# A change to a kernel

A Trainium2 kernel in raw Bass. Each change is traced through the code before it is run; then its result is given, and at the end why.

## The inputs

From the reference program:

~~~python
kernel_name = 'mk_gps_d1_gnn_r64_01d85c'
~~~

The reference program's inputs, by name, type and shape:

~~~text
x: float32 [50000, 256]
src: int32 [12500]
dst: int32 [12500]
edge_attr_64: float32 [12500, 64]
edge_weight: float32 [12500]
node_type_100: int32 [50000]
L0_gnn_embed_table: float32 [100, 256]
L0_gnn_W_dist: float32 [64, 256]
L0_gnn_b_dist: float32 [256]
L0_gnn_W_comb: float32 [512, 256]
L0_gnn_b_comb: float32 [256]
L0_mix_t: float32 [4]
L0_mix_w_qkv: float32 [256, 384]
L0_mix_mem_kv: float32 [2, 4, 32, 4]
L0_mix_w_out: float32 [128, 256]
L0_mix_b_out: float32 [256]
L0_mix_g_out: float32 [256]
L0_mix_g_pre: float32 [256]
L0_ffn_attention_mask: float32 [8, 1, 1, 64]
L0_ffn_wr: float32 [256, 1]
L0_ffn_br: float32 [1]
L0_ffn_w1: float32 [256, 1024]
L0_ffn_b1: float32 [1024]
L0_ffn_w2: float32 [1024, 256]
L0_ffn_b2: float32 [256]
~~~

## The kernel

This version passes the check below. Parts that the changes do not touch are left out, as marked.

~~~python
from contextlib import ExitStack
import numpy as np
import concourse.bass as bass
# ... lines 4 to 9 stand in the diff
AX = mybir.AxisListType
P = 128
J = 4
BLOCK = P * J
# ... lines 14 to 20 left out
        self.i, self.base = i, base
# ... lines 22 to 31 left out
    def ring(self, k):
        return self.base % k
    def within(self, count):
        return self.i is not None or 0 <= self.base < count
# ... lines 36 to 45 left out
def graph_layer(nc, a, out):
    x_d = a["x"]
    N, C = x_d.shape
    E = a["src"].shape[0]
# ... lines 50 to 55 left out
    FF = a["L0_ffn_w1"].shape[1]
    NB = -(-N // BLOCK)
    COLS = NB * J
    TAIL = (N - (NB - 1) * BLOCK) // J
    NT = -(-E // P)
    assert C == 2 * P and HID == P and N % J == 0 and 0 < TAIL < P and NT == NB and NB % 2 == 0
    FULL_LANES, LAST_LANE = E // NT, E % NT
    K_SEL = N // 2 - 1
# ... lines 64 to 67 left out
    FK = FF // P
    REL = J + 1
    HI_LO = ((0, 0), (1, 0), (0, 1))
    ctx = ExitStack()
    with ctx:
        def sb(name, shape, dt=F32):
            return ctx.enter_context(nc.sbuf_tensor(name, shape, dt))
        def sem(name):
            return ctx.enter_context(nc.semaphore(name))
# ... lines 77 to 87 stand in the diff
        wk_s = sb("wk_s", [P, 2, 2, P], BF16)
        wq_s = sb("wq_s", [P, 2, 2, P], BF16)
        wc_s = sb("wc_s", [P, 2, 2, C], BF16)
        w1_s = sb("w1_s", [P, 2, 2, FF], BF16)
        w2_s = sb("w2_s", [P, 2, FK, C], BF16)
        wv_f = sb("wv_f", [P, 2, P])
# ... lines 94 to 96 left out
        bias_b = sb("bias_b", [P, 3, C], BF16)
# ... lines 98 to 103 left out
        mem_v = sb("mem_v", [P, MEM])
        g_f = sb("g_f", [P, C])
        inv_sd = sb("inv_sd", [P, COLS])
        inv_rms = sb("inv_rms", [P, COLS])
        shift = sb("shift", [P, COLS])
        agg_row = sb("agg_row", [P, COLS], I32)
# ... lines 110 to 116 stand in the diff
            def __init__(self):
# ... lines 118 to 124 stand in the diff
                if dt != F32:
                    v = v.bitcast(dt)
                names = " ".join(f"d{k}" for k in range(len(dims)))
                kw = {f"d{k}": dims[k] for k in range(len(dims))}
                return v.rearrange(f"p ({names}) -> p {names}", **kw) if len(dims) > 1 else v
        la = Layout()
# ... lines 131 to 133 left out
        e_t = la(2, BLOCK)
# ... lines 135 to 139 left out
        run_max = la(4)
        neg_max = la(4)
        blk_max = la(4)
        decay = la(4)
        row_sum = la(4)
# ... lines 145 to 149 left out
        dst_p = la(NT)
        dst_c = la(NT)
        ei = la(3, NT, dt=I32)
        cut = la(NT)
        cut2 = la(NT)
        hot_p = la(2, P, dt=BF16)
        hot_c = la(2, COLS, dt=BF16)
        zero = la(C)
        count = la(COLS)
# ... lines 159 to 174 left out
        msg_t = la(2, C)
        contrib = la(2, C)
        st_qkv = la(2, 3 * P)
# ... lines 178 to 184 stand in the diff
        acc_t = la(2, P)
        mem_e = la(MEM)
        mem_t = la(2, P)
# ... lines 188 to 207 left out
        powb_in = lb(2, 2, J)
        powb_out = lb(2, 2, J)
        idx_b = lb(4, J, dt=I32)
# ... lines 211 to 216 stand in the diff
        t_rank = lt(COLS)
        t_rk = lt(3, NB)
        t_ri = lt(3, COLS, dt=I32)
        t_lane = lt(COLS)
        t_rel = lt(COLS)
        t_first = lt(NB)
# ... lines 223 to 230 stand in the diff
        part_t = lt(REL, P)
        first_c = lt(1)
        place = lt(REL, LISTED)
        pad_far = lt(LISTED)
# ... lines 235 to 247 left out
        psum = [ctx.enter_context(nc.psum_tensor(f"bank{k}", [P, 512], F32)) for k in range(8)]
        constants_ready = sem("constants_ready")
        pool_init = sem("pool_init")
        dve_init = sem("dve_init")
        weights_in = sem("weights_in")
# ... lines 253 to 258 stand in the diff
        hot_ready = sem("hot_ready")
        hot_used = sem("hot_used")
        counted = sem("counted")
# ... lines 262 to 275 left out
        keys_ready = sem("keys_ready")
        max_step = sem("max_step")
        exp_ready = sem("exp_ready")
        et_ready = sem("et_ready")
# ... lines 280 to 294 left out
        merged = sem("merged")
        merged_t = sem("merged_t")
# ... lines 297 to 329 left out
        ln_step = sem("ln_step")
        o_ready = sem("o_ready")
        o_stored = [sem(f"o_stored{k}") for k in range(2)]
# ... lines 333 to 338 stand in the diff
        hotl_ready = sem("hotl_ready")
        hotl_used = sem("hotl_used")
        part_ready = sem("part_ready")
# ... lines 342 to 361 left out
        def wait(eng, s, value):
            if isinstance(value, int):
                if value > 0:
                    eng.wait_ge(s, value)
            else:
                if eng is nc.gpsimd:
                    eng.reg_mov(pool_count, value)
                    eng.wait_ge(constants_ready, 1)
                    eng.wait_ge(s, pool_count)
                else:
                    eng.wait_ge(s, value)
                    eng.wait_ge(constants_ready, 1)
        def rows_of(s, count=NB):
            return TAIL if s.is_last(count) else P
# ... lines 376 to 383 left out
        N_WEIGHTS = 21
        block = ctx.enter_context(nc.Block())
        @block.sync
        def _(sp):
            def load(dst, src, spread=False):
                sp.dma_start(dst, src, allow_slow_non_contiguous=spread).then_inc(weights_in, 16)
            sp.wait_ge(pool_init, 5)
            n_full = FULL_LANES * NT
            for k, name in enumerate(("dst", "src")):
                sp.dma_start(ends[0:FULL_LANES, k], a[name][0:n_full].rearrange("(p t) -> p t", t=NT)).then_inc(edges_in, 16)
                sp.dma_start(ends[FULL_LANES:FULL_LANES + 1, k, 0:LAST_LANE], a[name][n_full:E].rearrange("(p t) -> p t", p=1)).then_inc(edges_in, 16)
            sp.dma_start(cut[0:FULL_LANES, :], a["edge_weight"][0:n_full].rearrange("(p t) -> p t", t=NT)).then_inc(edges_in, 16)
            sp.dma_start(cut[FULL_LANES:FULL_LANES + 1, 0:LAST_LANE], a["edge_weight"][n_full:E].rearrange("(p t) -> p t", p=1)).then_inc(edges_in, 16)
# ... lines 397 to 417 left out
            sp.dma_start(agg_tab.rearrange("(p r) c -> p r c", p=P), zero.unsqueeze(1).to_broadcast([P, TABLE // P, C])).then_inc(table_zeroed, 16)
            sp.wait_ge(slots_ready, 1)
            sp.dma_start(slot_tab.rearrange("(b p j) o -> p b (j o)", p=P, j=J), slot_i.rearrange("p (b j) -> p b j", j=J)).then_inc(slots_stored, 16)
            def load_a(s):
                if s.within(NB):
                    wait(sp, normed, (s - 3).n)
                    sp.dma_start(x_r[0:rows_of(s), s.ring(4)], x_block(x_d, s)).then_inc(x_in[s.ring(4)], 16)
            run_steps(sp, 0, NB - 1, *LOOP_A, load_a)
            sp.wait_ge(stage_a_done, 1)
            def traffic_b(s):
                ld, st = s + 3, s - 6
                if ld.within(NB):
                    wait(sp, u_ready, (ld - 3).n)
                    sp.dma_start(x_r[0:rows_of(ld), ld.ring(4)], x_block(x_d, ld)).then_inc(xb_in[ld.ring(4)], 16)
                if st.within(NB):
                    wait(sp, o_ready, (st + 1).n)
                    sp.dma_start(x_block(out, st), o_b[0:rows_of(st), st.ring(2)]).then_inc(o_stored[st.ring(2)], 16)
# ... lines 435 to 438 left out
        def _(pool):
            g = nc.gpsimd
            g.iota(ends[:, 0], pattern=[[0, NT]], base=N, channel_multiplier=0).then_inc(pool_init, 1)
            g.memset(cut, 0.0).then_inc(pool_init, 1)
            g.iota(ends[:, 1], pattern=[[0, NT]], base=0, channel_multiplier=0).then_inc(pool_init, 1)
# ... lines 444 to 449 stand in the diff
            g.memset(ones_b[:], 1.0)
            g.memset(ones[:], 1.0).then_inc(constants_ready, 1)
            pool.wait_ge(constants_ready, 1)
            g.affine_select(out=ident[:], in_=ones[:], compare_op=ALU.is_equal, fill=0.0, base=0, pattern=[[-1, P]], channel_multiplier=1)
            g.affine_select(out=before[:], in_=ones[:], compare_op=ALU.is_gt, fill=0.0, base=0, pattern=[[1, P]], channel_multiplier=-1)
            g.affine_select(out=earlier[:], in_=ones[:], compare_op=ALU.is_gt, fill=0.0, base=0, pattern=[[-1, P]], channel_multiplier=1)
            g.affine_select(out=same_head[:].rearrange("p (h d) -> p h d", d=DH), in_=ones[:].rearrange("p (h d) -> p h d", d=DH),
                            compare_op=ALU.is_ge, fill=0.0, base=0, pattern=[[-DH, HEADS], [0, DH]], channel_multiplier=1).then_inc(constants_ready, 1)
# ... lines 458 to 463 stand in the diff
                nxt = s + 2
                if nxt.ring(2) == 0 and nxt.within(NB):
                    k = nxt.ring(4) // 2
# ... lines 467 to 469 left out
                if t.within(NT):
# ... lines 471 to 474 left out
                    g.indirect_dma_start(kind_c[:, k:k + 1], None, a["node_type_100"].rearrange("(n o) -> n o", o=1),
                                         bass.IndirectOffsetOnAxis(ap=end_c[:, k, 1:2], axis=0), bounds_check=N - 1, oob_is_err=False).then_inc(kinds_in[k], 16)
                    g.indirect_dma_start(slot_c[:, k:k + 1], None, slot_tab,
                                         bass.IndirectOffsetOnAxis(ap=end_c[:, k, 0:1], axis=0), bounds_check=NB * BLOCK - 1, oob_is_err=False).then_inc(slots_in[k], 16)
                t = s + 1
                if t.within(NT):
# ... lines 481 to 483 left out
                    g.indirect_dma_start(emb[:, k], None, a["L0_gnn_embed_table"],
                                         bass.IndirectOffsetOnAxis(ap=kind_c[:, k:k + 1], axis=0), bounds_check=SPECIES - 1, oob_is_err=False).then_inc(emb_in[k], 16)
# ... lines 486 to 492 left out
            pool.wait_ge(added, 16 * NT)
            pool.wait_ge(stage_a_done, 1)
            def step_b(s):
# ... lines 496 to 511 left out
                if t.within(NB):
# ... lines 513 to 516 left out
                    g.tensor_tensor(v, v, q_inv[0:n, k].unsqueeze(2).to_broadcast([n, 16, DH]), ALU.mult).then_inc(q_scaled, 1)
# ... lines 518 to 546 left out
                pool.wait_ge(scattered[k], 16 * J * len(range(k, NC, 4)))
        @block.scalar
        def _(act):
# ... lines 550 to 555 stand in the diff
                    n = rows_of(b)
                    wait(act, et_ready, b.n + 1)
                    wait(act, sums_ready, (b - 1).n)
                    sc.copy(e_n[0:n, b.ring(2)], psum[3][0:n, :]).then_inc(en_ready, 1)
                if s.within(NB):
                    n = rows_of(s)
                    wait(act, xt_ready, s.n + 1)
                    wait(act, keys_ready, (s - 1).n)
                    for k in range(2):
                        ins = sc.copy(xs_a[:, s.ring(2), 0, k].rearrange("p (j r) -> p j r", j=J)[:, :, 0:n],
                                      psum[k][:].rearrange("p (j r) -> p j r", j=J)[:, :, 0:n])
                    ins.then_inc(xhi_ready, 1)
                t = s
                if t.within(NT):
# ... lines 570 to 588 stand in the diff
                    pr = pair[:, k4 // 2]
                    wait(act, scale_step, b.of(5, 2) + 5)
                    wait(act, x_in[k4], b.of(16, 4) + 16)
                    wait(act, sums_ready, (b - 3).n)
# ... lines 593 to 598 stand in the diff
                    wait(act, added, (t - 1).of(16, 1))
                    sc.copy(contrib[:, t.ring(2)], psum[6][:, C:2 * C]).then_inc(contrib_ready, 1)
            run_steps(act, -1, NB + 1, *LOOP_A, step_a)
            act.wait_ge(g_step, 2)
            sc.activation(mem_e, mem_k[:], ACT.Exp, bias=neg_max[:, (NB - 1) % 4:(NB - 1) % 4 + 1], accum_out=small[:, 8:9]).then_inc(g_act, 1)
            def step_b(s):
                b = s - 3
                if b.within(NB):
# ... lines 607 to 609 left out
                    sc.copy(q_t[:, b.ring(2)].rearrange("p (j r) -> p j r", j=J)[:, :, 0:n], psum[3][:].rearrange("p (j r) -> p j r", j=J)[:, :, 0:n]).then_inc(qt_ready, 1)
# ... lines 611 to 628 left out
                if b.within(NB):
                    n, k = rows_of(b), b.ring(2)
                    wait(act, qmax_step, 2 * b.n + 2)
                    for j in range(J):
                        col = b.n * J + j
                        ins = sc.activation(q_e[0:n, k, j * P:(j + 1) * P], q_e[0:n, k, j * P:(j + 1) * P], ACT.Exp,
                                            scale=inv_rms[0:n, bass.ds(col, 1)])
                    ins.then_inc(q_exp, 1)
                b = s - 3
                if b.within(NB):
                    n = rows_of(b)
                    wait(act, mix_ready, b.n + 1)
                    for j in range(J):
                        ins = sc.activation(sq_junk[0:n, j], psum[6 + j // 2][0:n, j % 2 * C:(j % 2 + 1) * C], ACT.Square,
                                            accum_out=sumsq[0:n, b.ring(4), j:j + 1])
# ... lines 644 to 653 left out
            def step_c(s):
                if s.within(NC):
                    for m in range(FK):
                        wait(act, h_ps, s.of(FK, 1) + m + 1)
                        wait(act, h_lo, s.of(FK, 1) + m - 3)
                        sc.activation(h_f[:, m % 4], psum[2 + m % 4][:], ACT.Gelu_apprx_tanh, bias=b1_c[:, m:m + 1]).then_inc(h_act, 1)
# ... lines 660 to 668 left out
        def _(dve):
            v = nc.vector
            def split(parts, whole, done=None):
                v.tensor_copy(parts[0], whole).then_inc(dve_init, 1)
                split.count += 1
                dve.wait_ge(dve_init, split.count)
                ins = v.tensor_tensor(parts[1], whole, parts[0], ALU.subtract)
                return ins
            split.count = 0
            def chain(ins):
                ins.then_inc(dve_init, 1)
                split.count += 1
                dve.wait_ge(dve_init, split.count)
            def ranks(mask, rank_out, tmp, turn):
                m3 = mask.rearrange("p (b j) -> p b j", j=J)
                r3 = rank_out.rearrange("p (b j) -> p b j", j=J)
                v.tensor_reduce(tmp[:, 0], m3, AX.X, ALU.add).then_inc(rank_in, 1)
                dve.wait_ge(rank_sums, turn)
                v.tensor_tensor_scan(tmp[:, 1], ones[:, 0:1].to_broadcast([P, NB]), psum[5][:, 0:NB], 0.0, ALU.mult, ALU.add).then_inc(rank_step, 1)
                dve.wait_ge(rank_step, 6 * turn - 5)
                v.tensor_tensor(tmp[:, 2], tmp[:, 1], psum[5][:, 0:NB], ALU.subtract).then_inc(rank_step, 1)
# ... lines 690 to 711 left out
            v.tensor_scalar(cut2, cut2, float(np.pi) / 2, None, ALU.add).then_inc(angle_ready, 1)
# ... lines 713 to 715 left out
            chain(v.tensor_tensor(ei[:, 1], ei[:, 1], ei[:, 2], ALU.bitwise_or))
            v.tensor_copy(dst_f, ends[:, 0])
            v.tensor_copy(dst_p, ei[:, 0])
            chain(v.tensor_copy(dst_c, ei[:, 1]))
# ... lines 720 to 727 stand in the diff
                for k in range(2):
                    hot(i * 2 + (2 + k), k, i * 2 + (1 + k))
            dve.wait_ge(counted, 1)
            chain(v.tensor_scalar(touched, psum[7][:, 0:COLS], 0.5, None, ALU.is_gt))
            ranks(touched, rank, rk, 1)
            chain(v.tensor_scalar(count, rank, FAR, None, ALU.subtract))
            chain(v.tensor_tensor(count, count, touched, ALU.mult))
# ... lines 735 to 767 stand in the diff
                    kb = b.ring(4)
                    wait(dve, exp_ready, b.n + 1)
                    wait(dve, sums_ready, b.n + 1)
                    wait(dve, acc_step, b.n)
                    v.scalar_tensor_tensor(denom, denom, decay[:, kb:kb + 1], row_sum[:, kb:kb + 1], ALU.mult, ALU.add)
                    v.scalar_tensor_tensor(acc, acc, decay[:, kb:kb + 1], psum[4][:, 0:C], ALU.mult, ALU.add).then_inc(acc_step, 1)
                b = s - 1
                if b.within(NB):
                    w, kb = rows_of(b) * J, b.ring(4)
                    wait(dve, keys_ready, b.n + 1)
                    v.tensor_reduce(blk_max[:, kb:kb + 1], psum[2][:, 0:w], AX.X, ALU.max).then_inc(max_step, 1)
                t = s + 1
                if t.within(NT):
# ... lines 781 to 784 left out
                    v.tensor_scalar(diag[:, k], ident[:], dst_f[:, bass.ds(t.n, 1)], None, ALU.mult).then_inc(edge_cols, 1)
                if (s - 1).within(NB):
                    wait(dve, max_step, 3 * (s - 1).n + 1)
                    p_ = (kb - 1) % 4
                    v.tensor_tensor(run_max[:, kb:kb + 1], blk_max[:, kb:kb + 1], run_max[:, p_:p_ + 1], ALU.max).then_inc(max_step, 1)
                t = s + 3
                if t.within(NT):
                    wait(dve, kinds_in[t.ring(4)], t.of(16, 4))
                    wait(dve, slots_in[t.ring(4)], t.of(16, 4))
                    v.tensor_copy(end_c[:, t.ring(4)], ends[:, :, bass.ds(t.n, 1)].rearrange("p a o -> p (a o)")).then_inc(ends_ready, 1)
                if (s - 1).within(NB):
                    wait(dve, max_step, 3 * (s - 1).n + 2)
                    v.tensor_scalar(neg_max[:, kb:kb + 1], run_max[:, kb:kb + 1], -1.0, None, ALU.mult).then_inc(max_step, 1)
                b = s + 1
                first = b.ring(2) == 0 and b.within(NB)
                if first:
                    k, at, cols = b.ring(4) // 2, b.of(5, 2), bass.ds(b.n * J, 2 * J)
# ... lines 802 to 808 left out
                    wait(dve, scale_step, at + 3)
# ... lines 810 to 813 left out
                if stats:
                    kq, at = q.ring(4) // 2, q.of(5, 2)
# ... lines 816 to 832 left out
                if stats:
                    wait(dve, stats_step, at + 1)
# ... lines 835 to 840 left out
                if edges:
                    wait(dve, dst_row, t.n + 1)
                    wait(dve, merged, (t - 1).n)
                    v.tensor_scalar(equal[:, k], psum[7][:, 0:P], dst_f[:, bass.ds(t.n, 1)], None, ALU.is_equal).then_inc(equal_ready, 1)
                if stats:
                    wait(dve, stats_step, at + 2)
                    v.scalar_tensor_tensor(pq[:, 3], pq[:, 1], 0.25, pq[:, 1], ALU.mult, ALU.mult).then_inc(stats_step, 1)
                if edges:
                    wait(dve, slots_in[k4], t.of(16, 4) + 16)
                    v.tensor_tensor(lead[:, k, 1:2], spare_row[:], slot_c[:, k4:k4 + 1], ALU.subtract).then_inc(lead_step, 1)
                    wait(dve, equal_ready, t.n + 1)
                    v.tensor_tensor_reduce(junk_p, equal[:, k], earlier[:], 1.0, 0.0, ALU.mult, ALU.add, lead[:, k, 0:1]).then_inc(lead_step, 1)
                if stats:
                    wait(dve, stats_step, at + 3)
# ... lines 855 to 858 left out
                if stats:
                    wait(dve, stats_step, at + 4)
# ... lines 861 to 865 left out
                if stats:
                    wait(dve, stats_step, at + 5)
                    v.reciprocal(pq[:, 5], pow_in[:, kq, 0]).then_inc(scale_step, 1)
                if edges:
                    wait(dve, filter_ready, t.n + 1)
                    wait(dve, emb_in[k4], t.of(16, 4) + 16)
                    v.scalar_tensor_tensor(msg[:, k], psum[5][:, 0:C], cut2[:, bass.ds(t.n, 1)], emb[:, k4], ALU.mult, ALU.mult).then_inc(msg_ready, 1)
                if stats:
                    wait(dve, scale_step, at + 1)
                    v.tensor_tensor(pq[:, 6], pq[:, 5], pq[:, 4], ALU.mult).then_inc(scale_step, 1)
                if stats:
                    wait(dve, scale_step, at + 2)
# ... lines 878 to 900 left out
            v.tensor_copy(small[:, 5:6], small[:, 4:5]).then_inc(stage_a_done, 1)
            def step_b(s):
                b = s + 2
                if b.within(NB):
                    k = b.ring(4)
                    wait(dve, s_ready, (b - 3).n)
                    v.tensor_copy(idx_b[:, k], agg_row[:, bass.ds(b.n * J, J)]).then_inc(idx_ready, 1)
# ... lines 908 to 943 left out
                if b.within(NB):
# ... lines 945 to 947 left out
                    v.tensor_reduce(q_max[0:n, k], q4, AX.X, ALU.max).then_inc(qmax_step, 1)
                    wait(dve, qmax_step, 2 * b.n + 1)
                    wait(dve, qt_ps, (b - 1).n)
                    v.tensor_tensor(q_e[0:n, k].rearrange("p (h d) -> p h d", d=DH), q4, q_max[0:n, k].unsqueeze(2).to_broadcast([n, 16, DH]), ALU.subtract).then_inc(qmax_step, 1)
# ... lines 952 to 959 left out
                if b.within(NB):
                    n, k = rows_of(b), b.ring(2)
                    wait(dve, q_exp, b.n + 1)
                    v.tensor_reduce(q_sum[0:n, k], q_e[0:n, k].rearrange("p (h d) -> p h d", d=DH), AX.X, ALU.add).then_inc(q_sums, 1)
# ... lines 964 to 974 left out
                if b.within(NB):
                    lb_, cols, at = ln_b[:, b.ring(2)], bass.ds(b.n * J, J), b.of(4, 1)
                    moments(b, (2, 3)).then_inc(ln_step, 1)
                    wait(dve, ln_step, at + 1)
# ... lines 979 to 982 left out
                    wait(dve, ln_step, at + 2)
# ... lines 984 to 986 left out
                    wait(dve, ln_step, at + 3)
# ... lines 988 to 1007 left out
            chain(v.tensor_copy(w_all[:, 0:COLS - J], stat2[:, 0:COLS - J, 2]))
            chain(v.tensor_copy(w_all[0:TAIL, COLS - J:COLS], stat2[0:TAIL, COLS - J:COLS, 2]))
            chain(v.tensor_scalar(t_rank, r, 1.0, None, ALU.add))
            chain(v.reciprocal(t_gt, t_rank))
            chain(v.tensor_tensor(t_rank, r, t_gt, ALU.mult))
# ... lines 1013 to 1018 stand in the diff
            chain(v.tensor_scalar(key, sgn, 31, None, ALU.logical_shift_left))
            chain(v.tensor_scalar(mask, sgn, 31, 31, ALU.logical_shift_left, ALU.arith_shift_right))
# ... lines 1021 to 1042 stand in the diff
            chain(v.tensor_tensor(t_cmp, t_cmp, t_eq, ALU.mult))
            chain(v.tensor_tensor(t_sel, t_cmp, t_gt, ALU.add))
            ranks(t_sel, t_rank, t_rk, 3)
# ... lines 1046 to 1050 left out
            chain(v.tensor_scalar(t_fi, t_fi, 7, None, ALU.logical_shift_right))
            chain(v.tensor_copy(t_first, t_fi))
            chain(v.tensor_copy(t_rel, t_ri[:, 2]))
            r3 = t_rel.rearrange("p (b j) -> p b j", j=J)
            chain(v.tensor_tensor(r3, r3, t_first.unsqueeze(2).to_broadcast([P, NB, J]), ALU.subtract))
# ... lines 1056 to 1073 stand in the diff
            for q in range(-(-NB // PER)):
                n = min(PER, NB - q * PER)
                pp = psum[1 + q][:, 0:n * 3 * REL].rearrange("p (b k r) -> p k r b", k=3, r=REL)
                p1, p2 = part[:, :, q * PER:q * PER + n], part2[:, :, q * PER:q * PER + n]
                bb = blk512[:, q * PER:q * PER + n].unsqueeze(1).to_broadcast([P, REL, n])
# ... lines 1079 to 1082 left out
            v.tensor_copy(small[:, 20:21], small[:, 18:19]).then_inc(part_ready, 1)
# ... lines 1084 to 1090 left out
            v.tensor_copy(small[:, 21:22], small[:, 20:21]).then_inc(part_in, 1)
# ... lines 1092 to 1097 left out
            def step_c(s):
                b = s + 1
                if s.within(NC):
                    k = s.ring(2)
                    wait(dve, y_ps, (s - 1).of(2, 1))
                    for m in range(FK):
# ... lines 1104 to 1106 left out
                        v.tensor_tensor(h_s[:, k, 1, m], h_f[:, m % 4], h_s[:, k, 0, m], ALU.subtract).then_inc(h_lo, 1)
# ... lines 1108 to 1126 left out
            def columns_c(b):
                k = b.ring(4)
                wait(dve, scattered[k], b.of(16 * J, 4))
                v.tensor_copy(row_c[:, k], list_keep[:, bass.ds(b.n * J, J)]).then_inc(cols_c, 1)
# ... lines 1131 to 1147 left out
        def _(pe):
            t_ = nc.tensor
            def mm(o, lhs, rhs, first, last):
                return t_.matmul(o, lhs, rhs, start=first, stop=last)
# ... lines 1152 to 1158 left out
            def rank_totals(mask_sums, turn):
                pe.wait_ge(rank_in, turn)
                mm(psum[4][:, 0:NB], before[:], mask_sums, True, True)
                mm(psum[5][:, 0:NB], ones[:], mask_sums, True, True).then_inc(rank_sums, 1)
            pe.wait_ge(constants_ready, 3)
            def count_tile(k, ready, first, last):
                wait(pe, hot_ready, ready)
# ... lines 1166 to 1175 left out
            pe.wait_ge(weights_ready, 1)
            def step_a(s):
                b = s - 2
                if b.within(NB):
                    n = rows_of(b)
                    wait(pe, exp_ready, b.n + 1)
# ... lines 1182 to 1184 left out
                    ins.then_inc(et_ready, 1)
                b = s - 1
                if b.within(NB):
# ... lines 1188 to 1190 left out
                    wait(pe, exp_ready, b.n)
                    three(psum[2][:, 0:n * J], lambda x, k: wk_s[:, x, k],
                          lambda y, k: xs_a[:, b.ring(2), y, k].rearrange("p (j r) -> p j r", j=J)[:, :, 0:n]).then_inc(keys_ready, 1)
# ... lines 1194 to 1202 left out
                if t.within(NT):
# ... lines 1204 to 1206 left out
                    t_.transpose(psum[5][:, 0:P], attr_c[:, k], ident[:]).then_inc(attr_tr, 1)
                    mm(psum[7][:, 0:P], ones[:], diag[:, k], True, True).then_inc(dst_row, 1)
                if t.within(NT):
                    wait(pe, attr_t_ready, t.n + 1)
                    mm(psum[5][:, 0:C], attr_t[0:RBF + 1, k], wd_f[:], True, True).then_inc(filter_ready, 1)
                t = s - 1
                if t.within(NT):
# ... lines 1214 to 1218 left out
                    ins.then_inc(merged, 1)
# ... lines 1220 to 1228 left out
                if t.within(NT):
                    k = t.ring(2)
                    wait(pe, merged_t, t.n + 1)
# ... lines 1232 to 1237 left out
            pe.wait_ge(exp_ready, NB)
# ... lines 1239 to 1243 left out
            t_.transpose(psum[1][0:MEM, P:2 * P], mem_v[:], ident[:]).then_inc(g_ps, 1)
# ... lines 1245 to 1247 left out
            mm(psum[2][:, 0:P], mem_t[0:MEM, 1], mem_t[0:MEM, 0], False, True).then_inc(g_ps, 1)
            pe.wait_ge(g_step, 7)
            pe.wait_ge(en_ready, NB)
            mm(psum[3][:, 0:C], ctx_t, wo_f[:], True, True).then_inc(g_ps, 1)
            pe.wait_ge(stage_a_done, 1)
            def step_b(s):
# ... lines 1254 to 1290 left out
                if b.within(NB):
# ... lines 1292 to 1294 left out
                    for j in range(J):
                        ins = t_.transpose(psum[3][:, j * P:j * P + n], q_e[0:n, b.ring(2), j * P:(j + 1) * P], ident[0:n, 0:n])
                    ins.then_inc(qt_ps, 1)
# ... lines 1298 to 1317 stand in the diff
            t_.transpose(psum[7][0:NB, 0:P], part[:, 4], ident[:])
            t_.transpose(psum[7][0:NB, P:2 * P], t_first, ident[:]).then_inc(part_tr, 1)
            pe.wait_ge(part_in, 1)
            for k in range(REL):
                ins = mm(psum[5][:, 0:LISTED], part_t[0:NB, k], place[0:NB, k], k == 0, k == REL - 1)
            ins.then_inc(list_ps, 1)
            def step_c(s):
                if s.within(NC):
# ... lines 1326 to 1328 left out
                    for m in range(FK):
                        wait(pe, h_act, s.of(FK, 1) + m - 3)
                        three(psum[2 + m % 4][:], lambda x, k: w1_s[:, x, k, m * P:(m + 1) * P], lambda y, k: xs_c[:, kk, y, k]).then_inc(h_ps, 1)
# ... lines 1332 to 1368 left out
~~~

## The check

Each version is built for the chip and then run in the instruction-level simulator with its race detector on. The run must end, and the outputs must be finite and agree with the reference within bounds. A version can fail by a data race, a semaphore race, a deadlock, NaN or inf, wrong values, a read of memory that it has not written, or a refusal by the build. The simulator fills memory that was never written with NaN and refuses most reads of bytes that still belong to an earlier tile.

## Change 1, to the kernel above

~~~diff
--- before.py
+++ after.py
@@ -4,6 +4,7 @@
 from concourse import mybir
 F32 = mybir.dt.float32
 BF16 = mybir.dt.bfloat16
+F16 = mybir.dt.float16
 I32 = mybir.dt.int32
 ALU = mybir.AluOpType
 ACT = mybir.ActivationFunctionType
@@ -77,11 +78,12 @@
         ident = sb("ident", [P, P])
         ones = sb("ones", [P, P])
         ones_b = sb("ones_b", [P, P], BF16)
-        bias_tmp = sb("bias_tmp", [P, C], BF16)
+        bias_tmp = sb("bias_tmp", [P, 3, C], BF16)
         before = sb("before", [P, P])
         earlier = sb("earlier", [P, P])
         same_head = sb("same_head", [P, P])
         iota_c = sb("iota_c", [P, max(COLS, LISTED, P)])
+        iota_h = sb("iota_h", [P, max(COLS, P)], F16)
         lane_id = sb("lane_id", [P, 1])
         spare_row = sb("spare_row", [P, 1])
         half_neg = sb("half_neg", [P, 16])
@@ -110,7 +112,7 @@
         stat2 = sb("stat2", [P, COLS, 4])
         dot2 = sb("dot2", [P, COLS])
         small = sb("small", [P, 64])
-        small_i = sb("small_i", [P, 8], I32)
+        small_i = sb("small_i", [P, 20], I32)
         AREA = 35000
         area = sb("area", [P, AREA])
         class Layout:
@@ -118,7 +120,7 @@
                 self.at = 0
             def __call__(self, *dims, dt=F32):
                 size = int(np.prod(dims))
-                words = size // 2 if dt == BF16 else size
+                words = size // 2 if dt in (BF16, F16) else size
                 v = area[:, self.at:self.at + words]
                 self.at += words
                 assert self.at <= AREA, self.at
@@ -178,7 +180,7 @@
         st_comb = la(2, C)
         g_pre = la(2)
         st_bias = la(3, C)
-        sp_bias = la(2, C)
+        sp_bias = la(2, 3, C)
         top_a = la.at
         st_w1 = la(2, FF)
         st_w2 = la(FK, C)
@@ -211,6 +213,7 @@
         lt = Layout()
         w_all = lt(COLS)
         t_cmp = lt(COLS)
+        t_cmp3 = lt(3, COLS)
         t_gt = lt(COLS)
         t_eq = lt(COLS)
         t_sel = lt(COLS)
@@ -223,8 +226,7 @@
         t_fi = lt(NB, dt=I32)
         j_pat = lt(COLS)
         hot5 = lt(COLS, 3, REL, dt=BF16)
-        hot_l = lt(4, J, P, dt=BF16)
-        iota_b = lt(P, dt=BF16)
+        hot_l = lt(2, J, P, dt=BF16)
         part = lt(REL, NB)
         part2 = lt(REL, NB)
         blk512 = lt(NB)
@@ -253,6 +255,10 @@
         edges_in = sem("edges_in")
         table_zeroed = sem("table_zeroed")
         weights_ready = sem("weights_ready")
+        qkv_scaled = sem("qkv_scaled")
+        comb_plus = sem("comb_plus")
+        halves_ready = sem("halves_ready")
+        pool_step = sem("pool_step")
         edge_prep = sem("edge_prep")
         angle_ready = sem("angle_ready")
         cos_ready = sem("cos_ready")
@@ -333,6 +339,7 @@
         t_step = sem("t_step")
         t_counts = sem("t_counts")
         t_total = sem("t_total")
+        t_key = sem("t_key")
         params_ready = sem("params_ready")
         params_stored = sem("params_stored")
         hot5_ready = sem("hot5_ready")
@@ -444,6 +451,7 @@
             g.memset(attr, 0.0).then_inc(pool_init, 1)
             g.memset(zero, 0.0).then_inc(pool_init, 1)
             g.iota(iota_c[:], pattern=[[1, iota_c.shape[1]]], base=0, channel_multiplier=0, allow_small_or_imprecise_dtypes=True)
+            g.iota(iota_h[:], pattern=[[1, iota_h.shape[1]]], base=0, channel_multiplier=0, allow_small_or_imprecise_dtypes=True)
             g.iota(lane_id[:], pattern=[[0, 1]], base=0, channel_multiplier=1, allow_small_or_imprecise_dtypes=True)
             g.iota(spare_row[:], pattern=[[0, 1]], base=SLOTS, channel_multiplier=1, allow_small_or_imprecise_dtypes=True)
             g.memset(half_neg[:], -0.5)
@@ -458,6 +466,29 @@
             pool.wait_ge(constants_ready, 2)
             g.affine_select(out=same_head[:].rearrange("p (h d) -> p h d", d=DH), in_=same_head[:].rearrange("p (h d) -> p h d", d=DH),
                             compare_op=ALU.is_ge, fill=0.0, base=DH - 1, pattern=[[DH, HEADS], [0, DH]], channel_multiplier=-1).then_inc(constants_ready, 1)
+            def chain(ins):
+                ins.then_inc(pool_step, 1)
+                chain.count += 1
+                pool.wait_ge(pool_step, chain.count)
+            chain.count = 0
+            pool.wait_ge(weights_in, 16 * N_WEIGHTS)
+            for k in range(2):
+                ins = g.tensor_tensor(st_comb[:, k, k * P:(k + 1) * P], st_comb[:, k, k * P:(k + 1) * P], ident[:], ALU.add)
+            ins.then_inc(comb_plus, 1)
+            g.memset(bias_b[96:128], 0.0)
+            chain(g.tensor_scalar(st_bias, st_bias, 1.0 / 32, None, ALU.mult))
+            chain(g.tensor_copy(bias_b[0:32], st_bias[0:32]))
+            chain(g.tensor_copy(bias_tmp[:], st_bias))
+            chain(g.tensor_tensor(sp_bias[:, 0], st_bias, bias_tmp[:], ALU.subtract))
+            chain(g.tensor_copy(bias_b[32:64], sp_bias[32:64, 0]))
+            chain(g.tensor_copy(bias_tmp[:], sp_bias[:, 0]))
+            chain(g.tensor_tensor(sp_bias[:, 1], sp_bias[:, 0], bias_tmp[:], ALU.subtract))
+            chain(g.tensor_copy(bias_b[64:96], sp_bias[64:96, 1]))
+            pool.wait_ge(halves_ready, 1)
+            for parts, whole in ((wq_s, st_qkv[:, :, 0:P]), (wk_s, st_qkv[:, :, P:2 * P]), (wc_s, st_comb), (w1_s, st_w1), (w2_s, st_w2)):
+                ins = g.tensor_tensor(parts[:, 1], whole, parts[:, 0], ALU.subtract)
+            ins.then_inc(weights_ready, 1)
+            pool.wait_ge(weights_ready, 1)
             pool.wait_ge(slots_stored, 16)
             pool.wait_ge(table_zeroed, 16)
             def step_a(s):
@@ -550,6 +581,16 @@
             sc = nc.scalar
             act.wait_ge(angle_ready, 1)
             sc.activation(cut2, cut2, ACT.Sin).then_inc(cos_ready, 1)
+            act.wait_ge(weights_in, 16 * N_WEIGHTS)
+            for k in range(2):
+                ins = sc.activation(st_qkv[:, k], st_qkv[:, k], ACT.Copy, scale=g_pre[:, k:k + 1])
+            ins.then_inc(qkv_scaled, 1)
+            act.wait_ge(qkv_scaled, 1)
+            act.wait_ge(comb_plus, 1)
+            sc.copy(wv_f[:], st_qkv[:, :, 2 * P:3 * P])
+            for parts, whole in ((wq_s, st_qkv[:, :, 0:P]), (wk_s, st_qkv[:, :, P:2 * P]), (wc_s, st_comb), (w1_s, st_w1), (w2_s, st_w2)):
+                ins = sc.copy(parts[:, 0], whole)
+            ins.then_inc(halves_ready, 1)
             def step_a(s):
                 b = s - 2
                 if b.within(NB):
@@ -570,19 +611,6 @@
                     wait(act, attr_tr, t.n + 1)
                     wait(act, filter_ready, (t - 1).n)
                     sc.copy(attr_t[0:RBF, t.ring(2)], psum[5][0:RBF, 0:P]).then_inc(attr_t_ready, 1)
-                t = s - 1
-                if t.within(NT):
-                    wait(act, merged, t.n + 1)
-                    sc.copy(msg_t[:, t.ring(2)], psum[6][:, 0:C]).then_inc(merged_t, 1)
-                b = s - 1
-                if b.within(NB):
-                    w = rows_of(b) * J
-                    k = b.ring(4)
-                    wait(act, keys_ready, b.n + 1)
-                    wait(act, max_step, 3 * b.n + 3)
-                    wait(act, et_ready, (b - 1).n)
-                    sc.activation(e_t[:, b.ring(2), 0:w], psum[2][:, 0:w], ACT.Exp, bias=neg_max[:, k:k + 1], accum_out=row_sum[:, k:k + 1])
-                    sc.activation(decay[:, k:k + 1], run_max[:, (k - 1) % 4:(k - 1) % 4 + 1], ACT.Exp, bias=neg_max[:, k:k + 1]).then_inc(exp_ready, 1)
                 b = s + 1
                 if b.within(NB):
                     n, k4, h = rows_of(b), b.ring(4), b.ring(2) * J
@@ -593,6 +621,19 @@
                     for j in range(J):
                         ins = sc.activation(xr[0:n, k4, j], x_r[0:n, k4, j], ACT.Identity, scale=pr[0:n, 7, h + j:h + j + 1], bias=pr[0:n, 9, h + j:h + j + 1])
                     ins.then_inc(normed, 1)
+                t = s - 1
+                if t.within(NT):
+                    wait(act, merged, t.n + 1)
+                    sc.copy(msg_t[:, t.ring(2)], psum[6][:, 0:C]).then_inc(merged_t, 1)
+                b = s - 1
+                if b.within(NB):
+                    w = rows_of(b) * J
+                    k = b.ring(4)
+                    wait(act, keys_ready, b.n + 1)
+                    wait(act, max_step, 3 * b.n + 3)
+                    wait(act, et_ready, (b - 1).n)
+                    sc.activation(e_t[:, b.ring(2), 0:w], psum[2][:, 0:w], ACT.Exp, bias=neg_max[:, k:k + 1], accum_out=row_sum[:, k:k + 1])
+                    sc.activation(decay[:, k:k + 1], run_max[:, (k - 1) % 4:(k - 1) % 4 + 1], ACT.Exp, bias=neg_max[:, k:k + 1]).then_inc(exp_ready, 1)
                 t = s - 1
                 if t.within(NT):
                     wait(act, contrib_ps, t.n + 1)
@@ -720,8 +761,8 @@
             def hot(t, k, used):
                 if used is not None:
                     wait(dve, hot_used, used)
-                v.tensor_scalar(hot_p[:, k], iota_c[:, 0:P], dst_p[:, bass.ds(t, 1)], None, ALU.is_equal)
-                v.tensor_scalar(hot_c[:, k], iota_c[:, 0:COLS], dst_c[:, bass.ds(t, 1)], None, ALU.is_equal).then_inc(hot_ready, 1)
+                v.tensor_scalar(hot_p[:, k], iota_h[:, 0:P], dst_p[:, bass.ds(t, 1)], None, ALU.is_equal)
+                v.tensor_scalar(hot_c[:, k], iota_h[:, 0:COLS], dst_c[:, bass.ds(t, 1)], None, ALU.is_equal).then_inc(hot_ready, 1)
             hot(0, 0, None)
             hot(1, 1, None)
             with dve.Fori(0, NT // 2 - 1) as i:
@@ -735,33 +776,12 @@
             v.tensor_scalar(agg_row[:], count, FAR, None, ALU.add)
             v.tensor_copy(slot_i, rank).then_inc(slots_ready, 1)
             dve.wait_ge(weights_in, 16 * N_WEIGHTS)
-            for k in range(2):
-                chain(v.tensor_scalar(st_qkv[:, k], st_qkv[:, k], g_pre[:, k:k + 1], None, ALU.mult))
-            chain(v.tensor_copy(wv_f[:], st_qkv[:, :, 2 * P:3 * P]))
-            chain(split([wq_s[:, 0], wq_s[:, 1]], st_qkv[:, :, 0:P]))
-            chain(split([wk_s[:, 0], wk_s[:, 1]], st_qkv[:, :, P:2 * P]))
-            for k in range(2):
-                chain(v.tensor_tensor(st_comb[:, k, k * P:(k + 1) * P], st_comb[:, k, k * P:(k + 1) * P], ident[:], ALU.add))
-            chain(split([wc_s[:, 0], wc_s[:, 1]], st_comb))
-            chain(split([w1_s[:, 0], w1_s[:, 1]], st_w1))
-            chain(split([w2_s[:, 0], w2_s[:, 1]], st_w2))
-            v.memset(bias_b[96:128], 0.0)
-            chain(v.tensor_scalar(st_bias, st_bias, 1.0 / 32, None, ALU.mult))
-            chain(v.tensor_copy(bias_b[0:32], st_bias[0:32]))
-            for k in range(3):
-                chain(v.tensor_copy(bias_tmp[:], st_bias[:, k]))
-                chain(v.tensor_tensor(sp_bias[:, 0], st_bias[:, k], bias_tmp[:], ALU.subtract))
-                chain(v.tensor_copy(bias_b[32:64, k], sp_bias[32:64, 0]))
-                chain(v.tensor_copy(bias_tmp[:], sp_bias[:, 0]))
-                chain(v.tensor_tensor(sp_bias[:, 1], sp_bias[:, 0], bias_tmp[:], ALU.subtract))
-                chain(v.tensor_copy(bias_b[64:96, k], sp_bias[64:96, 1]))
             chain(v.tensor_reduce(wr_sum[:], wr_r[:], AX.X, ALU.add))
             chain(v.tensor_reduce(run_max[:, 3:4], mem_k[:], AX.X, ALU.max))
             dve.wait_ge(cos_ready, 1)
             chain(v.tensor_scalar(cut2, cut2, 1.0, 0.5, ALU.add, ALU.mult))
             chain(v.tensor_scalar(cut, cut, CUTOFF, None, ALU.is_lt))
-            v.tensor_tensor(cut2, cut2, cut, ALU.mult).then_inc(weights_ready, 1)
-            dve.wait_ge(weights_ready, 1)
+            chain(v.tensor_tensor(cut2, cut2, cut, ALU.mult))
             def step_a(s):
                 b = s - 3
                 if b.within(NB):
@@ -1013,6 +1033,8 @@
             v.tensor_copy(stat2[:, :, 1], t_rank).then_inc(params_ready, 1)
             key, bit, mask, cand, fl, take, sgn = (small_i[:, k:k + 1] for k in range(7))
             cnt = small[:, 16:17]
+            cnt3 = small[:, 32:35]
+            cand3, fl3, unit3, take3 = (small_i[:, 8 + 3 * k:11 + 3 * k] for k in range(4))
             v.tensor_scalar(t_cmp, w_all, 0.0, None, ALU.is_ge, ALU.add, accum_out=cnt).then_inc(t_counts, 1)
             dve.wait_ge(t_total, 1)
             chain(v.tensor_scalar(sgn, psum[0][:, 0:1], K_SEL - 0.5, None, ALU.is_lt))
@@ -1021,22 +1043,38 @@
             chain(v.tensor_scalar(mask, mask, 0x7FFFFFFF, None, ALU.bitwise_and))
             chain(v.memset(take, 1))
             chain(v.tensor_scalar(bit, take, 30, None, ALU.logical_shift_left))
-            with dve.Fori(0, 31) as i:
-                v.tensor_tensor(cand, key, bit, ALU.bitwise_or).then_inc(t_step, 1)
-                wait(dve, t_step, i * 5 + 1)
-                v.tensor_tensor(fl, cand, mask, ALU.bitwise_xor).then_inc(t_step, 1)
-                wait(dve, t_step, i * 5 + 2)
-                v.tensor_scalar(t_cmp, w_all, fl.bitcast(F32), None, ALU.is_lt, ALU.add, accum_out=cnt).then_inc(t_counts, 1)
-                wait(dve, t_total, i + 2)
-                v.scalar_tensor_tensor(take, psum[0][:, 0:1], P * COLS - K_SEL + 0.5, bit, ALU.is_lt, ALU.mult).then_inc(t_step, 1)
-                wait(dve, t_step, i * 5 + 3)
-                v.tensor_tensor(key, key, take, ALU.bitwise_or).then_inc(t_step, 1)
-                v.tensor_scalar(bit, bit, 1, None, ALU.logical_shift_right).then_inc(t_step, 1)
-                wait(dve, t_step, i * 5 + 5)
+            chain(v.tensor_tensor(cand, key, bit, ALU.bitwise_or))
+            chain(v.tensor_tensor(fl, cand, mask, ALU.bitwise_xor))
+            v.tensor_scalar(t_cmp, w_all, fl.bitcast(F32), None, ALU.is_lt, ALU.add, accum_out=cnt).then_inc(t_counts, 1)
+            dve.wait_ge(t_total, 2)
+            few = P * COLS - K_SEL + 0.5
+            chain(v.scalar_tensor_tensor(take, psum[0][:, 0:1], few, bit, ALU.is_lt, ALU.mult))
+            chain(v.tensor_tensor(key, key, take, ALU.bitwise_or))
+            for m in range(3):
+                chain(v.memset(unit3[:, m:m + 1], m + 1))
+            chain(v.tensor_scalar(unit3, unit3, 28, None, ALU.logical_shift_left))
+            with dve.Fori(0, 15) as i:
+                v.tensor_tensor(cand3, unit3, key.to_broadcast([P, 3]), ALU.bitwise_or).then_inc(t_step, 1)
+                wait(dve, t_step, i * 6 + 1)
+                v.tensor_tensor(fl3, cand3, mask.to_broadcast([P, 3]), ALU.bitwise_xor).then_inc(t_step, 1)
+                wait(dve, t_step, i * 6 + 2)
+                for m in range(3):
+                    ins = v.tensor_scalar(t_cmp3[:, m], w_all, fl3[:, m:m + 1].bitcast(F32), None, ALU.is_lt, ALU.add, accum_out=cnt3[:, m:m + 1])
+                ins.then_inc(t_counts, 1)
+                wait(dve, t_total, i + 3)
+                v.scalar_tensor_tensor(take3, psum[0][:, 0:3], few, unit3[:, 0:1].to_broadcast([P, 3]), ALU.is_lt, ALU.mult).then_inc(t_step, 1)
+                wait(dve, t_step, i * 6 + 3)
+                v.tensor_scalar(unit3, unit3, 2, None, ALU.logical_shift_right).then_inc(t_step, 1)
+                v.tensor_tensor(take3[:, 0:1], take3[:, 0:1], take3[:, 1:2], ALU.add).then_inc(t_step, 1)
+                wait(dve, t_step, i * 6 + 5)
+                v.tensor_tensor(take3[:, 2:3], take3[:, 0:1], take3[:, 2:3], ALU.add).then_inc(t_step, 1)
+                wait(dve, t_step, i * 6 + 6)
+                v.tensor_tensor(key, key, take3[:, 2:3], ALU.bitwise_or).then_inc(t_key, 1)
+                wait(dve, t_key, i + 1)
             chain(v.tensor_tensor(fl, key, mask, ALU.bitwise_xor))
             chain(v.tensor_scalar(t_eq, w_all, fl.bitcast(F32), None, ALU.is_equal))
             v.tensor_scalar(t_gt, w_all, fl.bitcast(F32), None, ALU.is_gt, ALU.add, accum_out=cnt).then_inc(t_counts, 1)
-            dve.wait_ge(t_total, 33)
+            dve.wait_ge(t_total, 18)
             chain(v.tensor_scalar(small[:, 18:19], psum[0][:, 0:1], -1.0, float(K_SEL), ALU.mult, ALU.add))
             ranks(t_eq, t_rank, t_rk, 2)
             chain(v.tensor_scalar(t_cmp, t_rank, small[:, 18:19], None, ALU.is_lt))
@@ -1056,18 +1094,22 @@
             chain(v.tensor_scalar(t_rel, t_rel, 1.0, None, ALU.add))
             chain(v.tensor_tensor(t_rel, t_rel, t_sel, ALU.mult))
             chain(v.tensor_scalar(t_rel, t_rel, 1.0, None, ALU.subtract))
-            chain(v.tensor_copy(iota_b, iota_c[:, 0:P]))
             chain(v.tensor_copy(t_ri[:, 0], iota_c[:, 0:COLS]))
             chain(v.tensor_scalar(t_ri[:, 0], t_ri[:, 0], J - 1, None, ALU.bitwise_and))
             chain(v.tensor_copy(j_pat, t_ri[:, 0]))
             chain(v.tensor_tensor(hot5[:, :, 0], t_rel.unsqueeze(2).to_broadcast([P, COLS, REL]), iota_c[:, 0:REL].unsqueeze(1).to_broadcast([P, COLS, REL]), ALU.is_equal))
             chain(v.tensor_scalar(hot5[:, :, 1], hot5[:, :, 0], lane_id[:, 0:1], None, ALU.mult))
             chain(v.tensor_tensor(hot5[:, :, 2], hot5[:, :, 0], j_pat.unsqueeze(2).to_broadcast([P, COLS, REL]), ALU.mult))
-            for b in range(NB):
-                if b >= 4:
-                    dve.wait_ge(hotl_used, b - 3)
-                v.tensor_tensor(hot_l[:, b % 4], t_lane[:, b * J:(b + 1) * J].unsqueeze(2).to_broadcast([P, J, P]),
-                                iota_b.unsqueeze(1).to_broadcast([P, J, P]), ALU.is_equal).then_inc(hotl_ready, 1)
+            def lanes(b, k):
+                for j in range(J):
+                    ins = v.tensor_scalar(hot_l[:, k, j], iota_h[:, 0:P], t_lane[:, bass.ds(b * J + j, 1)], None, ALU.is_equal)
+                ins.then_inc(hotl_ready, 1)
+            for b in range(2):
+                lanes(b, b)
+            with dve.Fori(0, NB // 2 - 1) as i:
+                for k in range(2):
+                    wait(dve, hotl_used, i * 2 + (k + 1))
+                    lanes(i * 2 + (2 + k), k)
             dve.wait_ge(hotl_used, NB)
             chain(v.tensor_scalar(blk512, iota_c[:, 0:NB], float(BLOCK), None, ALU.mult))
             PER = 512 // (3 * REL)
@@ -1298,20 +1340,24 @@
             run_steps(pe, 0, NB + 2, *LOOP_B, step_b)
             pe.wait_ge(t_counts, 1)
             mm(psum[0][:, 0:1], ones[:], small[:, 16:17], True, True).then_inc(t_total, 1)
-            with pe.Fori(0, 31) as i:
-                wait(pe, t_counts, i + 2)
-                mm(psum[0][:, 0:1], ones[:], small[:, 16:17], True, True).then_inc(t_total, 1)
-            pe.wait_ge(t_counts, 33)
+            pe.wait_ge(t_counts, 2)
+            mm(psum[0][:, 0:1], ones[:], small[:, 16:17], True, True).then_inc(t_total, 1)
+            with pe.Fori(0, 15) as i:
+                wait(pe, t_counts, i + 3)
+                mm(psum[0][:, 0:3], ones[:], small[:, 32:35], True, True).then_inc(t_total, 1)
+            pe.wait_ge(t_counts, 18)
             mm(psum[0][:, 0:1], ones[:], small[:, 16:17], True, True).then_inc(t_total, 1)
             rank_totals(t_rk[:, 0], 2)
             rank_totals(t_rk[:, 0], 3)
             PER = 512 // (3 * REL)
-            for b in range(NB):
-                pe.wait_ge(hotl_ready, b + 1)
-                q, at = b // PER, b % PER * 3 * REL
-                for j in range(J):
-                    ins = mm(psum[1 + q][:, at:at + 3 * REL], hot_l[:, b % 4, j], hot5[:, b * J + j].rearrange("p k r -> p (k r)"), j == 0, j == J - 1)
-                ins.then_inc(hotl_used, 1)
+            for q in range(-(-NB // PER)):
+                with pe.Fori(0, min(PER, NB - q * PER) // 2) as i:
+                    for k in range(2):
+                        wait(pe, hotl_ready, i * 2 + (q * PER + k + 1))
+                        for j in range(J):
+                            ins = mm(psum[1 + q][:, bass.ds(i * (6 * REL) + k * 3 * REL, 3 * REL)], hot_l[:, k, j],
+                                     hot5[:, bass.ds(i * (2 * J) + ((q * PER + k) * J + j), 1)].rearrange("p o k r -> p (o k r)"), j == 0, j == J - 1)
+                        ins.then_inc(hotl_used, 1)
             pe.wait_ge(part_ready, 1)
             for k in range(4):
                 t_.transpose(psum[6][0:NB, k * P:(k + 1) * P], part[:, k], ident[:])
~~~

### Trace

1. Hunks in order.
- `F16` added; `bias_tmp` becomes [P,3,C]; new `iota_h` (F16); `small_i` widens from 8 to 20; `Layout` counts F16 as half words; `sp_bias` becomes (2,3,C).
- `lt`: new `t_cmp3`; `hot_l` drops from 4 slots to 2; `iota_b` removed.
- New semaphores `qkv_scaled`, `comb_plus`, `halves_ready`, `pool_step`, `t_key`.
- Pool: iota of `iota_h`; the `st_comb` add, bias split and low weight halves move here, along with the `weights_ready` increment.
- Scalar: `st_qkv` scaling, `wv_f`, high halves; the `merged_t` and Exp blocks move behind the `normed` block.
- Vector: `hot` reads `iota_h`; weight preparation removed; the threshold search becomes 1 + 15 trips (`t_step`, `t_counts`, `t_total`, `t_key`, `psum[0][:, 0:3]`); `lanes` in a `Fori`.
- Tensor: matching count loop; `hot_l` matmuls in a `Fori` per bank `psum[1 + q]`.

2. Space. `la` grows by 2·3·256 − 2·256 = 1024 words ahead of `top_a`. SBUF grows by 1024 bytes (`bias_tmp`), 2·max(COLS,P) bytes and 48 bytes. `area` alone is 140000 bytes. The other allocations are left out, so neither total can be formed.

3. Waits removed with the vector block. The old `weights_ready` came after all earlier vector work, and vector waited on it. Is any vector read now uncovered? `cut2` is chained on vector, and `cos_ready` is still awaited. Printed vector stage-A lines read no weight. Stage-B use lies behind tensor results, and tensor keeps `pe.wait_ge(weights_ready, 1)`. Pool still waits `slots_stored`, which follows `slots_ready`. Scalar's `decay` for b=0 reads `run_max[:, 3:4]` after `max_step` 3, which vector reaches after the chained reduce. The vector lines between `cos_ready` use and the left-out regions cannot be checked further.

4. Cycle in the preparation? Pool: `weights_in` 336 → `comb_plus` → bias chain → waits `halves_ready`. Scalar: `angle_ready`, `weights_in`, `qkv_scaled`, `comb_plus` → `halves_ready`. Sync issues the weight loads (left out, ahead of the `agg_tab` line) before `sp.wait_ge(slots_ready, 1)`. `comb_plus` precedes pool's wait on `halves_ready`, so the chain is acyclic.

5. Data order there. Scalar scales `st_qkv` in place, increments on k=1, and waits on itself; the Trainium skill (PSUM — Partial Sum Buffer) gives ScalarE a strict FIFO queue. `st_comb` is read after `comb_plus`. Pool's subtracts read `parts[:, 0]` and `whole` after `halves_ready`, incremented by the last copy, and `sc.copy(wv_f…)` stands ahead of it. `ident` was written before `constants_ready` reached 2, which pool awaits. The `bias_b[96:128]` memset has no increment; chained instructions and `weights_ready` follow on pool, and no other write touches those partitions. `iota_h` is written before the `constants_ready` 1 increment; vector's own wait on it is left out, but `hot` already needed `iota_c`, written one line earlier without its own increment.

6. Legality on pool. All operands are SBUF. The partition ranges start at 0, 32, 64, 96 with 32 partitions, the same in and out, so each core reads its own partitions, and each read follows a `chain` wait. Shapes: `bias_tmp[:]`, `st_bias` and `sp_bias[:, 0]` are all [P,3,C]. On an F16 iota, the call passes `allow_small_or_imprecise_dtypes=True`; otherwise the Trainium skill does not say. F16 holds integers exactly to 2048; COLS = 4·NB stays under that since `psum[7][:, 0:COLS]` bounds it by 512.

7. Scalar reorder: does `normed` of b = s+1, now ahead of `merged_t` and Exp of s−1, wait on something that needs them? Its waits: `scale_step`, `x_in`, `sums_ready` (b−3).n = s−2. `scale_step` comes from vector step s for even b. Ahead of it in vector step s, among others: `exp_ready` and `sums_ready` s−2 for block s−3; `keys_ready` s for block s−1; `max_step`. Scalar gave Exp of block s−3 in step s−2. Keys of block s−1 need `exp_ready` s−1 (block s−2, scalar step s−1) and `xhi_ready`, which still precedes. Nothing printed needs block s−1's Exp. The statistics of the pair come from an earlier vector step, after `filter_ready` of its edge tile, which needs `attr_t_ready`, unmoved. Conversely `max_step` 3s is given by vector before its scale work. At s=−1 only b=0 is live; at s=NB, of the reordered blocks, only the s−1 blocks are. Tensor's use of `normed` (lines 1194–1237, partly left out) only arrives earlier.

8. Search counts. `t_counts`: 1 (sign), 2 (bit 30), 3..17 (15 trips), 18 (final). Tensor waits 1, 2, i+3, 18; `t_total` mirrors this, and vector waits 1, 2, i+3, 18. `t_step` gains six per trip: 1 cand3, 2 fl3, 3 take3, 4 shift, 5 first add, 6 second add. Waits at trip 0: 1, 2, 3, 5, 6; trip 14: 85…90. The shift of `unit3` follows the wait at 3, after its last read. The next `cand3` follows waits 5 and `t_key`. `psum[0]` is rewritten only after `t_counts` i+4, behind the `take3` wait. `cnt3` is rewritten after `t_total` i+3. `small[:, 32:35]` is written before tensor reads it; other users of those columns are not printed. `small_i` slices end at 8+9+3 = 20, inside.

9. Search values. `unit3` starts at 1,2,3 shifted by 28: 3·2^28 < 2^31. Fifteen trips cover shifts 28, 26, …, 0, so bits 29..0, plus bit 30: 31 bits as before. The old predicate accepts a candidate while the count below it is under `few`; greedy search relies on that being monotone in the key, so the number of accepted candidates among 1,2,3 is the two-bit digit. Sums reach at most 3·2^s, exact in fp32. NaN patterns: with positive sign the real data keep the key far below 0x7F800000 only if candidates there are rejected. With bit 30 taken, cand 3·2^28 gives 0x70000000, finite and rejected. A NaN needs bits 30..24 all set in the key, which finite thresholds do not give. With negative sign `fl3` = cand xor 0x7FFFFFFF keeps low bits set; it is NaN only when cand bits 30..23 are all clear. Bit-30 candidate 0xC0000000 maps to about −2; such a prefix arises only for a threshold near −inf.

10. `lanes` ring. b=0,1 fill slots 0,1; trip i writes b = 2i+2+k after `hotl_used` 2i+k+1 = b−1, meaning block b−2 was consumed. The last trip i = NB/2−2 gives b = NB−1. Tensor: PER = 512//15 = 34, even, and NB is even, so each `min(...)//2` is exact and slot k = b mod 2. It waits `hotl_ready` b+1; offset i·30 + k·15 equals (b mod 34)·15, at most 495+15 = 510. The `hot5` index is b·4+j. `start` on j=0 clears the bank's bits only after the previous group closed, data kept. The increment sits on the last of four vector writes. Register-held offsets on a matmul output and moving operand are new for these lines; printed code uses `bass.ds` only on vector and scalar, and the builder's handling is not shown.

11. Weighing. No certain fault follows. Counts, ring and digit arithmetic close. Open risks: the 1024 extra `la` words against `AREA`, the F16 iota, dynamic matmul offsets, and left-out waits around the scalar reorder. The riskiest new access is vector rewriting the two-slot `hot_l` under tensor reads, closed by `wait(dve, hotl_used, i * 2 + (k + 1))`. A pass is expected.

Verdict before the run: it passes the check (chance of passing: 57 in 100).

### Result

The version failed with a data race.

~~~text
RaceCondition: Serialization hazard (Pool instruction with Q7 core 6 writing SBUF partitions 96-111 then Pool instruction with Q7 core 0 writing SBUF partitions 96-111): the earlier instruction is Pool instruction #24 and engine Pool is only synchronized with Pool instructions through #21 when the current instruction issues; two Q7 cores both reading, or both writing, the same 16 SBUF partitions at the same time can corrupt data and hang the Pool engine (seen on trn2 hardware). Make the Pool engine wait for the earlier instruction's completion before it issues the current one.
Earlier instruction:
I-341 :  PL TensorTensor out=[dt.float32@area_set+27651:[[35000, 128], [1, 128]]] in=[dt.float32@area_set+27651:[[35000, 128], [1, 128]], dt.float32@ident_set:[[128, 128], [1, 128]]] op=AluOpType.add  update:S[comb_plus]++1
Current instruction:
I-342 :  PL Memset out=[dt.bfloat16@bias_b_set+73728:[[768, 32], [1, 768]]] mode=Const constant=0 
~~~

## Trying a fix

The message sets Pool #24, the second `st_comb` add signalling `comb_plus`, against the memset of `bias_b[96:128]`. Pool counts its Q7 cores from the operand's start partition. The add starts at 0, so core 6 writes 96-111; the memset starts at 96, so core 0 writes 96-111. Nothing printed between them waits, and Pool is synchronized only through #21. Change 1 moved this memset to Pool; step 6 wrongly gave each core its own partitions. A repair must await #24 first: its increment exists, so Pool can wait on `comb_plus`. The same slip follows the memset: the `st_bias` `tensor_scalar` starts at 0 and core 6 writes 96-111 with no wait, so the memset needs `chain`. The later copies at 32 and 64 have chained waits on both sides.

~~~diff
--- before.py
+++ after.py
@@ -476,5 +476,6 @@
                 ins = g.tensor_tensor(st_comb[:, k, k * P:(k + 1) * P], st_comb[:, k, k * P:(k + 1) * P], ident[:], ALU.add)
             ins.then_inc(comb_plus, 1)
-            g.memset(bias_b[96:128], 0.0)
+            pool.wait_ge(comb_plus, 1)
+            chain(g.memset(bias_b[96:128], 0.0))
             chain(g.tensor_scalar(st_bias, st_bias, 1.0 / 32, None, ALU.mult))
             chain(g.tensor_copy(bias_b[0:32], st_bias[0:32]))
~~~

The wait on `comb_plus` closes the pair in the message, and `chain` closes the following one; `chain.count` keeps the later targets in step. Pool's new wait is on its own earlier add, so it adds no cycle. The run stopped early, so a second fault may lie behind this one: the scalar reorder, the vector wait that was removed, the digit search, or the matmuls with register offsets. The first three traced cleanly on printed lines, which favours a pass. Chance of passing: 74 in 100.

The patched version passed the check.

The run confirms the cause: the pair is gone and the whole check passes. Both added orderings are real, so the patch cures the fault, though the patched version was not run on a chip. The `chain` half was not tested alone. All of the change stays; given up is the overlap of the memset with its Pool neighbours, and so of the adds with the `st_bias` scaling. The printed code shows no other place to mend.

## Why change 1 failed

The rule is the message's: two Q7 cores must not both write, or both read, the same 16 partitions at once, even in different tensors (`area` against `bias_b`). The Trainium skill (GPSIMD Engine Reference) says consecutive Pool instructions are no barrier between cores. In the passing kernel these lines ran on vector, where no Q7 cores are involved. What the message reports was seen on trn2 hardware.

The trace in hindsight. Step 5 saw the spot and dismissed it: "The `bias_b[96:128]` memset has no increment; … no other write touches those partitions." The last clause is false. The `st_comb` add just before it and the `st_bias` scaling just after it both write partitions 96-127; only the bytes differ. The step tested overlap by tensor and never by partition and core.

Step 6 took it that "each core reads its own partitions" and closed on `chain` waits for reads, without looking at the memset's neighbours. That is false for operands that start at 32, 64 or 96, since the cores are counted from the start partition. Nor does each read follow a `chain` wait: the `st_bias` scaling has none before it. The printed code showed the memset as the only instruction of the bias sequence with no wait before or after it: `comb_plus` was incremented on pool but awaited only by scalar.

Step 9's bit count for a positive threshold holds: a NaN candidate needs bits 30..23 all set, and as the digit at shift 22 can supply bit 23, the key before it needs bits 30..24. Its clause that finite thresholds do not give such a key is too broad: 0x7F000000 is the finite value 2^127. The argument needs a threshold below that. The counts in steps 8 and 10 recount correctly. Step 11 ranked `hot_l` riskiest instead of this pair.

To carry over. When work moves onto GpSimd, compare the start partitions of each instruction's operands with those of every Pool instruction that no completion wait or explicit drain separates from it. If the starts differ, so that different cores would both read or both write the same 16 partitions, a completion wait or an explicit drain has to stand between the two, even when the tensors differ.
